# Two residual graph attention layers: additive scores, then bilinear scores

A Trainium2 kernel in raw Bass, and a series of changes to it. Each change is traced through the code, then its result is given.

The kernel runs two attention layers over N = 4096 nodes of D = 512 features, so NT = 32 row tiles, NQ = 4 quarters of QW = 1024 columns, and C = 4. Large operands are kept as pairs of fp16 halves (`V_hi` and `V_lo`, the two halves of `K`, `PT`), and each product is three accumulating matmuls in PSUM. For each row tile the vector engine masks the scores, the scalar engine takes the exponentials and the high halves, the vector engine takes the low halves, the sync queue transposes `p_nat` into `PT`, and the tensor engine multiplies by V into `ps_o`. Every engine has its own instruction stream, and only counting semaphores such as `v_lo_done`, `p_lo_done`, `pv_done` and `o_relu` order them. Much memory is shared over time: the weights lie inside `score`, `shared`, `PT`, `adj_sb` and the tail of V, and value blocks rotate over the three banks of `ps_v`.

## The inputs

The reference program's inputs, by name, type and shape:

~~~text
x: float32 [4096, 512]
adj: int32 [4096, 4096]
L0_gnn_W: float32 [512, 512]
L0_gnn_a1: float32 [512, 1]
L0_gnn_a2: float32 [512, 1]
L1_gnn_Wf: float32 [512, 512]
L1_gnn_bf: float32 [512]
L1_gnn_Wg: float32 [512, 512]
L1_gnn_bg: float32 [512]
L1_gnn_W: float32 [512, 512]
L1_gnn_bW: float32 [512]
~~~

## The kernel

This version passes the check below. Parts that the changes do not touch are left out, as marked.

~~~python
from contextlib import ExitStack
import concourse.bass as bass
from concourse import mybir
F32 = mybir.dt.float32
F16 = mybir.dt.float16
BF16 = mybir.dt.bfloat16
I32 = mybir.dt.int32
ALU = mybir.AluOpType
ACT = mybir.ActivationFunctionType
AX_X = mybir.AxisListType.X
P = 128
SLOPE = 0.2
EPS = 1e-5
H_SCALE = 2.0 ** 10
W_SCALE = 2.0 ** 12
Q_SCALE = 2.0 ** 9
S_SCALE = Q_SCALE * H_SCALE
P_SCALE = 2.0 ** 14
MASK = 9e15 * S_SCALE
def graph_layers(nc, x, adj, W0, a1, a2, Wf, bf, Wg, bg, W1, bW, out):
    N, D = x.shape
    NT = N // P
    C = D // P
    NQ = 4
    QW = N // NQ
    JQ = QW // P
    JB = 512
    NJ = N // JB
    BQ = QW // JB
    x1 = nc.dram_tensor("x1_scratch", [N, D], F32, kind="Internal").ap()
    with ExitStack() as ctx:
        def sb(name, shape, dt):
            return ctx.enter_context(nc.sbuf_tensor(name, shape, dt))
        def sem(name):
            return ctx.enter_context(nc.semaphore(name))
        V_hi = sb("V_hi", [P, NT, D], F16)
        V_lo = sb("V_lo", [P, NT, D], F16)
        K = sb("K", [P, 2, C, N], F16)
# ... lines 39 to 42 left out
        PT = sb("PT", [P, NQ, 2, JQ, P], F16)
# ... lines 44 to 69 left out
        rowsum = sb("rowsum", [P, 1], F32)
        rinv = sb("rinv", [P, 2], F32)
        def f32_rows(region):
            return region.bitcast(F32).rearrange("p (c n) -> p c n", n=D)
        K_hi, K_lo = K[:, 0], K[:, 1]
        K_blocks = K[:, :, :, :].rearrange("p s c n -> p (s c) n")
        pt_flat = PT[:, :, :, :, :].rearrange("p q s j i -> p (q s j i)")
        w_f32 = score[:, 0:C * D].rearrange("p (c n) -> p c n", c=C)
        W0_16 = pt_flat[:, 2 * C * D:4 * C * D].rearrange("p (s c n) -> p s c n", s=2, c=C)
        w1_f32 = shared[:, 0:C * D].rearrange("p (c n) -> p c n", c=C)
        W1_16 = score[:, C * D:2 * C * D].bitcast(F16).rearrange("p (s c n) -> p s c n", s=2, c=C)
        vecs = f32_rows(adj_sb[:, :, :].rearrange("p a b -> p (a b)"))
        v_tail = [V[:, NT // 2:NT, :].rearrange("p a b -> p (a b)") for V in (V_hi, V_lo)]
        wf_nat = f32_rows(v_tail[0][:, 0:2 * C * D])
        wg_nat = f32_rows(v_tail[0][:, 2 * C * D:4 * C * D])
        xin = [f32_rows(pt_flat[:, 0:2 * C * D]), f32_rows(v_tail[1][:, 2 * C * D:4 * C * D])]
        pn32 = p_nat[:, :, :, :].rearrange("p a b c -> p (a b c)").bitcast(F32)
        diag = pn32[:, 0:D]
        junk = pn32[:, D:2 * D]
# ... lines 89 to 93 left out
        h_halves = [h_nat[:, :, :]] + [t.bitcast(F16).rearrange("p (s n) -> p s n", s=2)
                                       for t in (work[:, :], xres[:, 0, :], xres[:, 1, :])]
        wl = [f32_rows(pt_flat[:, i * 2 * C * D:(i + 1) * 2 * C * D]) for i in range(2)]
        ws = p_nat[:, :, :, :].rearrange("p a b (c n) -> p a (b c) n", n=D)
        sh16 = shared[:, :].bitcast(F16).rearrange("p (m s c n) -> p m s c n", m=2, s=2, c=C)
        M_hi, M_lo = sh16[:, 0, 0], sh16[:, 0, 1]
        q_hi, q_lo = sh16[:, 1, 0], sh16[:, 1, 1]
        ps_o = [ctx.enter_context(nc.psum_tensor(f"ps_o{i}", [P, D], F32)) for i in range(2)]
        ps_q = [ctx.enter_context(nc.psum_tensor(f"ps_q{i}", [P, D], F32)) for i in range(2)]
        ps_s = [ctx.enter_context(nc.psum_tensor(f"ps_s{i}", [P, JB], F32)) for i in range(4)]
        ps_v = [[ps_q[0], ps_q[1], ps_s[3]], [ps_q[0], ps_q[1], ps_o[0]]]
        V1_M, V1_Q = 18, 24
        ps_f, ps_row, ps_col = ps_s[0], ps_s[1], ps_s[2]
        NG = NT // 4
        V_TAIL = 3 * (NG - 1) + 1
        def group_values(g):
            if isinstance(g, int) and g < 2:
                return [(n, n % 3) for n in ((0, 1, 2), (3,))[g]]
            return [(g * 3 + (k - 2), (k + 1) % 3) for k in range(3)]
        def evacuated(g):
            if not isinstance(g, int):
                return group_values(g)
            return {0: [], 1: group_values(0), 2: group_values(1) + group_values(2)}.get(g, group_values(g))
        w0_in = sem("w0_in")
        params_in = sem("params_in")
        x_in = [sem(f"x_in{i}") for i in range(8)]
        xres_in = [sem(f"xres_in{i}") for i in range(2)]
        adj_in = [sem(f"adj_in{i}") for i in range(2)]
        h0_out = [sem(f"h0_out{i}") for i in range(8)]
        h1_out = sem("h1_out")
        pt_in = [sem(f"pt_in{q}") for q in range(NQ)]
        x1_out = [sem(f"x1_out{i}") for i in range(2)]
        y_out = [sem(f"y_out{i}") for i in range(2)]
        w1_in = sem("w1_in")
        wfg_in = sem("wfg_in")
        wt_in = [sem(f"wt_in{i}") for i in range(2)]
        stood = sem("stood")
        consts = sem("consts")
        zeroed = sem("zeroed")
        tick = sem("tick")
        w_split = sem("w_split")
        w_hi_done = sem("w_hi_done")
        picks_done = sem("picks_done")
        spread_out = sem("spread_out")
# ... lines 138 to 183 left out
        def at_least(eng, semaphore, value):
            if not isinstance(value, int) or value > 0:
                eng.wait_ge(semaphore, value)
        def query_bank(g, c):
            return (ps_s[c] if isinstance(g, int) and g == 0 else ps_q[c % 2])[:, :]
        def until(eng, semaphore, value):
            if isinstance(value, int):
                at_least(eng, semaphore, value)
            else:
                eng.wait_ge(semaphore, value).then_inc(stood, 1)
        def in_threes(eng, lo, hi, body):
            with eng.Fori(lo // 3, hi // 3, 1) as three:
                for k in range(3):
                    body(three * 3 + k, k)
        def in_pairs(eng, count, body, peeled=1):
            for n in range(2 * peeled):
                body(n, n % 2)
            with eng.Fori(peeled, count // 2 - 1, 1) as pair:
                for r in range(2):
                    body(pair * 2 + r, r)
            body(count - 2, 0)
            body(count - 1, 1)
        def rows(t, n):
            return t[bass.ds(n * P, P), :]
        block = ctx.enter_context(nc.Block())
        @block.sync
        def _(sp):
            def broadcast(v):
                return v.rearrange("(a n) -> a n", a=1).broadcast_to([P, D])
            def load_x(n, r4, g2):
                sp.dma_start(xin[g2][:, r4, :], rows(x, n)).then_inc(x_in[4 * g2 + r4], 16)
            for n in range(4):
                load_x(n, n, 0)
            sp.dma_start(w_f32, W0.rearrange("(c p) n -> p c n", p=P)).then_inc(w0_in, 16)
            for i, v in enumerate((a1, a2)):
                sp.dma_start(vecs[:, i, :], broadcast(v.rearrange("a b -> (a b)"))).then_inc(w0_in, 16)
            for n in range(4):
                load_x(n + 4, n, 1)
            def group0(g, g2):
                for r in range(4):
                    n = g * 4 + r
                    until(sp, h_hi_done, n + 1)
                    until(sp, h_lo_done, n + 1)
                    if r == 0:
                        until(sp, f_ready, g - 1)
                    sp.dma_start_transpose(K_blocks[:, :, bass.ds(n * P, P)],
                                           h_halves[r].rearrange("p s n -> p (s n)")).then_inc(h0_out[4 * g2 + r], 16)
            def group0_and_x(g, g2):
# ... lines 232 to 235 left out
                if isinstance(g, int) and g == 0:
                    for i, v in enumerate((bf, bg)):
                        sp.dma_start(vecs[:, 2 + i, :], broadcast(v)).then_inc(params_in, 16)
                    sp.dma_start(wf_nat, Wf.rearrange("(c p) n -> p c n", p=P)).then_inc(params_in, 16)
                    sp.dma_start(wg_nat, Wg.rearrange("(c p) n -> p c n", p=P)).then_inc(params_in, 16)
            in_pairs(sp, NG, group0_and_x)
            sp.wait_ge(vectors_done, 1)
            def load_adj(n, q, at):
                until(sp, mask_done, at + q - 1)
                sp.dma_start(adj_sb[:, q % 2, :], adj[bass.ds(n * P, P), q * QW:(q + 1) * QW]).then_inc(adj_in[q % 2], 16)
            def transpose_p(q, at):
                until(sp, p_lo_done, at + q + 1)
                until(sp, pv_done, at - NQ + q + 1)
                sp.dma_start_transpose(PT[:, q].rearrange("p s j i -> p (s j) i"),
                                       p_nat[:, q % 2].rearrange("p s n -> p (s n)")).then_inc(pt_in[q], 16)
            def store_x1(n, r):
                until(sp, x1_done, n + 1)
                sp.dma_start(rows(x1, n), xres[:, r, :]).then_inc(x1_out[r], 16)
            def load_xres(n, r, stored):
                if stored is not None:
                    sp.wait_ge(x1_out[r], stored)
                    until(sp, h_done, NT + n - 1)
                sp.dma_start(xres[:, r, :], rows(x, n)).then_inc(xres_in[r], 16)
            def transpose_h1(n):
                until(sp, h_hi_done, NT + n + 1)
                until(sp, h_lo_done, NT + n + 1)
                sp.dma_start_transpose(K_blocks[:, :, bass.ds(n * P, P)],
                                       h_nat[:, :, :].rearrange("p s n -> p (s n)")).then_inc(h1_out, 16)
# ... lines 264 to 267 left out
            load_adj(1, 0, NQ)
            load_adj(1, 1, NQ)
            for r in range(4):
                sp.wait_ge(h0_out[4 + r], NG // 2 * 16)
            load_xres(0, 0, None)
            load_xres(1, 1, None)
            def layer0(n, r):
                early = isinstance(n, int) and n < 2
                last = isinstance(n, int) and n == NT - 1
                if last:
                    sp.wait_ge(z_done, NT * NQ)
                    sp.dma_start(w1_f32, W1.rearrange("(c p) n -> p c n", p=P)).then_inc(w1_in, 16)
                transpose_p(0, n * NQ)
                if not last:
                    load_adj(n + 1, 2, n * NQ + NQ)
                transpose_p(1, n * NQ)
                if not last:
                    load_adj(n + 1, 3, n * NQ + NQ)
                if not early:
                    store_x1(n - 2, r)
                    transpose_h1(n - 2)
                if isinstance(n, int) and n == 0:
                    sp.wait_ge(v_ready, NT)
                if last:
                    sp.dma_start(vecs[:, 2, :], bW.rearrange("(a n) -> a n", a=1).broadcast_to([P, D])).then_inc(w1_in, 16)
                    sp.dma_start(adj_sb[:, 0, :], adj[0:P, 0:QW]).then_inc(adj_in[0], 16)
                transpose_p(2, n * NQ)
                if not (isinstance(n, int) and n >= NT - 2):
                    load_adj(n + 2, 0, n * NQ + 2 * NQ)
                transpose_p(3, n * NQ)
                if not (isinstance(n, int) and n >= NT - 2):
                    load_adj(n + 2, 1, n * NQ + 2 * NQ)
                if not early:
                    load_xres(n, r, (n - r) * 8)
            in_pairs(sp, NT, layer0)
            for n in range(NT - 2, NT):
                store_x1(n, n % 2)
                transpose_h1(n)
            sp.wait_ge(pv_done, NT * NQ)
            for i, w in enumerate((Wf, Wg)):
                sp.dma_start(wl[i], w.rearrange("(c p) n -> p c n", p=P)).then_inc(wfg_in, 16)
            for i in range(2):
                sp.wait_ge(w_split, 2 + i + 1)
                for half in range(2):
                    for c in range(C):
                        sp.dma_start_transpose(sh16[:, i, half, :, c * P:(c + 1) * P],
                                               ws[:, half, c, :]).then_inc(wt_in[i], 16)
            B = NT * NQ
            sp.wait_ge(v_biased, NT)
            sp.dma_start(adj_sb[:, 1, :], adj[0:P, QW:2 * QW]).then_inc(adj_in[1], 16)
            load_adj(0, 2, B)
            load_adj(0, 3, B)
            load_adj(1, 0, B + NQ)
            load_adj(1, 1, B + NQ)
            for r in range(2):
                sp.wait_ge(x1_out[r], NT // 2 * 16)
                sp.wait_ge(h_done, 2 * NT)
                sp.dma_start(xres[:, r, :], x1[r * P:(r + 1) * P, :]).then_inc(xres_in[r], 16)
            def layer1(n, r):
# ... lines 327 to 348 left out
        def _(pool):
            nc.gpsimd.memset(ident, 0.0).then_inc(zeroed, 1)
            nc.gpsimd.memset(ones, 1.0).then_inc(consts, 1)
            nc.gpsimd.memset(mhalf[:, :], -0.5).then_inc(zeroed, 1)
# ... lines 353 to 357 left out
            def inverse_deviation(k, tiles, used):
                s = slice(0, tiles)
                until(pool, aggr_done, k + 1)
                nc.gpsimd.tensor_scalar(ve[:, s], mean_var[:, s, 1], EPS, H_SCALE ** -2,
                                        ALU.add, ALU.mult).then_inc(ve_done, 1)
                pool.wait_ge(ve_done, k + 1)
                at_least(pool, h_done, used)
# ... lines 365 to 371 left out
        def _(act):
            def split_hi(w, hi, loaded, value, done):
                act.wait_ge(loaded, value)
                nc.scalar.mul(hi, w, W_SCALE).then_inc(done, 1)
# ... lines 376 to 415 left out
            def mask(q, at):
                act.wait_ge(adj_in[q % 2], at * 8 + 16 * (q // 2 + 1))
                at_least(act, z_done, at + q - 1)
                nc.scalar.activation(mask_sb[:, q % 2, :], adj_sb[:, q % 2, :], ACT.Relu,
                                     bias=mask_bias[:, :], scale=-MASK).then_inc(mask_done, 1)
            def exp_quarter(q, at, scale):
                nc.scalar.activation(score[:, q * QW:(q + 1) * QW], score[:, q * QW:(q + 1) * QW], ACT.Exp,
                                     bias=neg_max[:, :], scale=scale,
                                     accum_out=qsum[:, q:q + 1]).then_inc(exp_done, 1)
            def p_hi(q, at):
# ... lines 426 to 428 left out
                else:
                    at_least(act, pt_in[q + 2], at * 4)
                nc.scalar.mul(p_nat[:, q % 2, 0, :], score[:, q * QW:(q + 1) * QW], P_SCALE).then_inc(p_hi_done, 1)
            def add_f1(n, q):
                s = slice(q * QW, (q + 1) * QW)
                until(act, z_done, n * NQ + q + 1)
                nc.scalar.activation(score[:, s], score[:, s], ACT.Identity,
                                     bias=f1[:, bass.ds(n, 1)]).then_inc(y_done, 1)
            def relu_out(n, r):
                act.wait_ge(pv_done, n * NQ + NQ)
                act.wait_ge(sum_chain, 2 * n + 2)
                at_least(act, h_used, n)
                nc.scalar.activation(work[:, :], ps_o[r][:, :], ACT.Relu, scale=rinv[:, r:r + 1]).then_inc(o_relu, 1)
            def norm1(n, r):
                act.wait_ge(shift_done, NG + n + 1)
                nc.scalar.activation(work[:, :], xres[:, r, :], ACT.Relu, bias=shift[:, 0:1],
                                     scale=rstd[:, 0:1]).then_inc(h_done, 1)
                act.wait_ge(h_done, NT + n + 1)
                at_least(act, h1_out, n * 16)
                nc.scalar.copy(h_nat[:, 0, :], work[:, :]).then_inc(h_hi_done, 1)
            tail = iter(range(V_TAIL + 3, NT))
            def spare(count=1):
                for _, v in zip(range(count), tail):
                    value_hi(v, v % 3)
            def layer0(n, r):
                first = isinstance(n, int) and n == 0
                early = isinstance(n, int) and n < 2
                last = isinstance(n, int) and n == NT - 1
                at = n * NQ
                if not early:
                    relu_out(n - 2, r)
                if first:
                    act.wait_ge(u_row_done, 1)
                at_least(act, sum_chain, 2 * n - 1)
                act.wait_ge(max_chain, 3 * n + 3)
                for q in range(2):
                    act.wait_ge(leaky_done, at + q + 1)
                    exp_quarter(q, at, 1.0)
                p_hi(0, at)
                if not last:
                    mask(0, at + NQ)
                if first:
                    spare()
                act.wait_ge(leaky_done, at + 3)
                exp_quarter(2, at, 1.0)
                p_hi(1, at)
                if not last:
                    mask(1, at + NQ)
                if first:
                    spare()
                act.wait_ge(leaky_done, at + 4)
                exp_quarter(3, at, 1.0)
                p_hi(2, at)
                if first:
                    spare()
                if not early:
                    norm1(n - 2, r)
                if not last:
                    mask(2, at + NQ)
                p_hi(3, at)
                if first:
                    spare()
                if not last:
                    add_f1(n + 1, 1)
                    mask(3, at + NQ)
                    add_f1(n + 1, 2)
                    add_f1(n + 1, 3)
                if first:
                    spare(NT)
# ... lines 498 to 501 left out
            value_hi(*last_values[0])
            spread_end(NG - 1)
            value_hi(*last_values[1])
            mask(2, 0)
            add_f1(0, 1)
            value_hi(*last_values[2])
            mask(3, 0)
            add_f1(0, 2)
            add_f1(0, 3)
            spare(3)
            in_pairs(act, NT, layer0)
            act.wait_ge(p_lo_done, NT * NQ)
            split_hi(w1_f32, W1_16[:, 0], w1_in, 2 * 16, w_hi_done)
            for n in range(NT - 2, NT):
                relu_out(n, n % 2)
                norm1(n, n % 2)
            def value_hi1(n, k):
                act.wait_ge(v_biased, n + 1)
                nc.scalar.copy(V_hi[:, bass.ds(n, 1), :],
                               ps_v[1][k][:, :].rearrange("p (a n) -> p a n", a=1)).then_inc(v_hi_done, 1)
            def weight_hi(i):
                act.wait_ge(wfg_in, 2 * 16)
                if i:
                    act.wait_ge(wt_in[0], 8 * 16)
                nc.scalar.mul(ws[:, 0], wl[i], W_SCALE).then_inc(w_hi_done, 1)
            def query_hi(g):
                for c in range(C):
                    act.wait_ge(q_biased, g * C + c + 1)
                    nc.scalar.copy(q_hi[:, c, :], query_bank(g, c)).then_inc(q_hi_done, 1)
            B = NT * NQ
            def relu_scores(n):
                at = B + n * NQ
                first = isinstance(n, int) and n == 0
                for q in range(NQ):
                    if not first:
                        mask(q, at)
                    act.wait_ge(p_lo_done, at - NQ + q + 1)
                    for b in range(BQ):
                        j = q * BQ + b
                        until(act, s_ready, n * NJ + j + 1)
                        nc.scalar.activation(score[:, j * JB:(j + 1) * JB], ps_s[j % 4][:, :], ACT.Relu,
                                             bias=u[:, bass.ds(n, 1)]).then_inc(s_relu, 1)
                    if first:
                        mask(q, at)
            def layer1(n, r4, queries):
                at = B + n * NQ
                act.wait_ge(sum_chain, 2 * NT + 2 * n)
                act.wait_ge(max_chain, 3 * NT + 2 * n + 2)
                for q in range(2):
                    exp_quarter(q, at, 1.0 / S_SCALE)
                p_hi(0, at)
                for q in range(2, NQ):
                    exp_quarter(q, at, 1.0 / S_SCALE)
                    p_hi(q - 1, at)
                p_hi(3, at)
                if not (isinstance(n, int) and n == NT - 1):
                    relu_scores(n + 1)
                if queries is not None:
                    query_hi(queries)
# ... lines 561 to 566 left out
            for c in range(C):
                nc.scalar.activation(M_hi[:, c, :], ps_s[c][:, :], ACT.Copy, scale=1.0 / W_SCALE).then_inc(m_hi_done, 1)
            in_threes(act, V1_M, V1_Q, value_hi1)
            query_hi(0)
# ... lines 571 to 581 left out
        def _(dve):
            ticks = [0]
            def ticked(ins):
                ins.then_inc(tick, 1)
                ticks[0] += 1
                return ticks[0]
            def split_lo(w, hi, lo):
                return nc.vector.scalar_tensor_tensor(out=lo, in0=w, scalar=W_SCALE, in1=hi,
                                                      op0=ALU.mult, op1=ALU.subtract)
            def dot(o, a, b, scale, acc):
                return nc.vector.tensor_tensor_reduce(out=o, in0=a, in1=b, scale=scale, scalar=0.0,
                                                      op0=ALU.mult, op1=ALU.add, accum_out=acc)
            def rank_one(pairs):
                t = ticks[0]
                for w, vec, scale, acc in pairs:
                    at_least(dve, tick, t)
                    t = ticked(dot(junk, w, vecs[:, vec, :], scale, acc))
                dve.wait_ge(tick, t)
# ... lines 600 to 606 left out
            def statistics0(g, g2):
                for r in range(4):
                    dve.wait_ge(x_in[4 * g2 + r], (g - g2) * 8 + 16)
                    nc.vector.bn_stats(stats[:, r, :], xin[g2][:, r, :]).then_inc(bn_done, 1)
                aggregate(g, 4, g * 4 + 4)
            def make_shift(k, tiles):
                s = slice(0, tiles)
                dve.wait_ge(rstd_done, k + 1)
                nc.vector.scalar_tensor_tensor(out=shift[:, s], in0=mean_var[:, s, 0], scalar=-1.0,
                                               in1=rstd[:, s], op0=ALU.mult, op1=ALU.mult).then_inc(shift_done, 1)
            def value_lo(n, k, scale=1.0 / W_SCALE, layer=0):
                dve.wait_ge(v_hi_done, layer * NT + n + 1)
                nc.vector.scalar_tensor_tensor(out=V_lo[:, bass.ds(n, 1), :],
                                               in0=ps_v[layer][k][:, :].rearrange("p (a n) -> p a n", a=1), scalar=scale,
                                               in1=V_hi[:, bass.ds(n, 1), :],
                                               op0=ALU.mult, op1=ALU.subtract).then_inc(v_lo_done, 1)
            def group0(g, g2):
                first = isinstance(g, int) and g == 0
                second = isinstance(g, int) and g == 1
                last = isinstance(g, int) and g == NG - 1
                for r in range(4):
                    if first and r == 2:
                        dve.wait_ge(w0_in, 3 * 16)
                        dve.wait_ge(w_hi_done, 1)
                        split_lo(w_f32, W0_16[:, 0], W0_16[:, 1]).then_inc(w_split, 1)
                    dve.wait_ge(h_hi_done, g * 4 + (r + 1))
                    nc.vector.tensor_tensor(h_halves[r][:, 1, :], h_f32[r], h_halves[r][:, 0, :],
                                            ALU.subtract).then_inc(h_lo_done, 1)
                if second:
                    for v in evacuated(1):
                        value_lo(*v)
                if not last:
                    statistics0(g + 1, 1 - g2)
                if first:
                    weight_vector0(0)
                if not last:
                    make_shift(g + 1, 4)
                if first:
                    weight_vector0(1)
                    halve_vectors0()
                if not second:
                    for v in evacuated(g):
                        value_lo(*v)
                if not (first or last) and isinstance(g, int) and g <= 3:
                    vectors1(g)
            def weight_vector0(v):
                rank_one([(w_f32[:, c, :], v, W_SCALE, vec_col[:, v, c:c + 1]) for c in range(C)])
            def halve_vectors0():
                w12_f32 = vec_col[:, 0:2, :].rearrange("p v c -> p c v")
                nc.vector.tensor_copy(w12[:, :, 0:2], w12_f32).then_inc(w12_hi, 1)
                dve.wait_ge(w12_hi, 1)
                nc.vector.tensor_tensor(w12[:, :, 2:4], w12_f32, w12[:, :, 0:2], ALU.subtract).then_inc(w12_done, 1)
                nc.vector.tensor_tensor(pick[:, :], ident[:, 0:2], ident[:, 2:4], ALU.add).then_inc(picks_done, 1)
                dve.wait_ge(picks_done, 1)
                nc.vector.tensor_scalar(pick_f2, ones[0:4, :], pick[0:4, 1:2], None, ALU.mult).then_inc(picks_done, 1)
            def vectors1(part):
                dve.wait_ge(params_in, 4 * 16)
                if part == 1:
                    rank_one([(wf_nat[:, c, :], 3, 1.0, vec_col[:, 2, c:c + 1]) for c in range(C)])
                elif part == 2:
                    rank_one([(wg_nat[:, c, :], 2, Q_SCALE, q_bias[:, c:c + 1]) for c in range(C)])
                else:
                    rank_one([(vecs[:, 2, :], 3, S_SCALE, bfbg[:, :])])
                    for c in range(C):
                        last = nc.vector.tensor_scalar(diag[:, c * P:(c + 1) * P], ident, vec_col[:, 2, c:c + 1],
                                                       None, ALU.mult)
                    last.then_inc(u_diag, 1)
                    nc.vector.memset(dots[:, :], 0.0).then_inc(vectors_done, 1)
            dve.wait_ge(consts, 4)
            statistics0(0, 0)
            make_shift(0, 4)
            in_pairs(dve, NG, group0, peeled=2)
            def masked(q, at):
                at_least(dve, p_lo_done, at - NQ + q + 1)
                until(dve, mask_done, at + q + 1)
                s = slice(q * QW, (q + 1) * QW)
                nc.vector.tensor_tensor_reduce(out=score[:, s], in0=shared[:, s], in1=mask_sb[:, q % 2, :], scale=1.0,
                                               scalar=-3e38, op0=ALU.subtract, op1=ALU.max,
                                               accum_out=qmax[:, q:q + 1]).then_inc(z_done, 1)
            def quarters_max():
                return nc.vector.reduce_max(rowmax[:, 0:1], qmax[:, :], AX_X)
            def add_f1(n):
                dve.wait_ge(z_done, n * NQ + 1)
                nc.vector.tensor_scalar(score[:, 0:QW], score[:, 0:QW], f1[:, bass.ds(n, 1)], None,
                                        ALU.add).then_inc(y0_done, 1)
            def leaky(n, q):
                s = slice(q * QW, (q + 1) * QW)
                if q == 0:
                    dve.wait_ge(y0_done, n + 1)
                else:
                    dve.wait_ge(y_done, n * (NQ - 1) + q)
                nc.vector.scalar_tensor_tensor(out=score[:, s], in0=score[:, s], scalar=SLOPE, in1=score[:, s],
                                               op0=ALU.mult, op1=ALU.max).then_inc(leaky_done, 1)
            def p_lo(q, at):
                dve.wait_ge(p_hi_done, at + q + 1)
                nc.vector.scalar_tensor_tensor(out=p_nat[:, q % 2, 1, :], in0=score[:, q * QW:(q + 1) * QW],
                                               scalar=P_SCALE, in1=p_nat[:, q % 2, 0, :],
                                               op0=ALU.mult, op1=ALU.subtract).then_inc(p_lo_done, 1)
            def row_sum(n):
                dve.wait_ge(exp_done, n * NQ + NQ)
# ... lines 707 to 709 left out
            def inverse_sum(n, r):
                dve.wait_ge(sum_chain, 2 * n + 1)
                nc.vector.reciprocal(rinv[:, r:r + 1], rowsum[:, :]).then_inc(sum_chain, 1)
            def residual0(n, r):
                dve.wait_ge(o_relu, n + 1)
                dve.wait_ge(xres_in[r], (n - r) * 8 + 16)
                nc.vector.tensor_tensor(xres[:, r, :], xres[:, r, :], work[:, :], ALU.add).then_inc(x1_done, 1)
                dve.wait_ge(x1_done, n + 1)
                nc.vector.bn_stats(stats[:, 0, :], xres[:, r, :]).then_inc(bn_done, 1)
                aggregate(NG + n, 1, n + (NT + 1))
            def products1(n):
                dve.wait_ge(h_hi_done, NT + n + 1)
                nc.vector.tensor_tensor(h_nat[:, 1, :], work[:, :], h_nat[:, 0, :], ALU.subtract).then_inc(h_lo_done, 1)
                dve.wait_ge(h_lo_done, NT + n + 1)
                dot(work[:, :], work[:, :], u_row[:, :], S_SCALE / H_SCALE, dots[:, :]).then_inc(h_used, 1)
                dve.wait_ge(h_used, n + 1)
                nc.vector.tensor_copy(u[:, bass.ds(n, 1)], dots[:, :]).then_inc(u_done, 1)
            tail = iter(range(V_TAIL + 3, NT))
            def spare(count=1):
                for _, v in zip(range(count), tail):
                    value_lo(v, v % 3)
            def layer0(n, r):
                first = isinstance(n, int) and n == 0
                early = isinstance(n, int) and n < 2
                last = isinstance(n, int) and n == NT - 1
                at = n * NQ
                if not first:
                    row_sum(n - 1)
                dve.wait_ge(z_done, at + NQ)
                quarters_max().then_inc(max_chain, 1)
                add_f1(n)
                dve.wait_ge(max_chain, 3 * n + 1)
                nc.vector.tensor_scalar(rowmax[:, 1:2], rowmax[:, 0:1], f1[:, bass.ds(n, 1)], -1.0,
                                        ALU.add, ALU.mult).then_inc(max_chain, 1)
                leaky(n, 0)
                dve.wait_ge(max_chain, 3 * n + 2)
                nc.vector.scalar_tensor_tensor(out=neg_max[:, :], in0=rowmax[:, 1:2], scalar=SLOPE,
                                               in1=rowmax[:, 1:2], op0=ALU.mult, op1=ALU.min).then_inc(max_chain, 1)
                if not first:
                    inverse_sum(n - 1, 1 - r)
                else:
                    spare()
                leaky(n, 1)
                leaky(n, 2)
                if first:
                    spare()
                leaky(n, 3)
                p_lo(0, at)
                if first:
                    spare()
                if not early:
                    residual0(n - 2, r)
                if not early:
                    make_shift(NG + n - 2, 1)
                p_lo(1, at)
                if first:
                    spare()
                if not last:
                    masked(0, at + NQ)
                p_lo(2, at)
                if first:
                    spare()
                if not last:
                    masked(1, at + NQ)
                if not early:
                    products1(n - 2)
                p_lo(3, at)
                if first:
                    spare()
                if not last:
                    masked(2, at + NQ)
                    masked(3, at + NQ)
                if first:
                    spare(NT)
# ... lines 784 to 791 left out
            masked(3, 0)
            spare()
            dve.wait_ge(u_spread, 1)
            nc.vector.tensor_copy(u_row[:, :], ps_row[:, :]).then_inc(u_row_done, 1)
            in_pairs(dve, NT, layer0)
            row_sum(NT - 1)
            inverse_sum(NT - 1, 1)
            dve.wait_ge(w1_in, 2 * 16)
            dve.wait_ge(w_hi_done, 2)
            split_lo(w1_f32, W1_16[:, 0], W1_16[:, 1]).then_inc(w_split, 1)
            t = ticked(nc.vector.tensor_scalar(vecs[:, 2, :], vecs[:, 2, :], H_SCALE, None, ALU.mult))
            dve.wait_ge(tick, t)
            for n in range(NT - 2, NT):
                residual0(n, n % 2)
                make_shift(NG + n, 1)
                products1(n)
            dve.wait_ge(u_done, NT)
            nc.vector.tensor_scalar(u[:, :], u[:, :], bfbg[:, :], None, ALU.add).then_inc(u_done, 1)
            def value1(n, k):
                dve.wait_ge(v_ready, NT + n + 1)
                nc.vector.scalar_tensor_tensor(out=ps_v[1][k][:, :], in0=ps_v[1][k][:, :], scalar=1.0 / W_SCALE,
                                               in1=vecs[:, 2, :], op0=ALU.mult, op1=ALU.add).then_inc(v_biased, 1)
                value_lo(n, k, 1.0, 1)
            def weight_lo(i):
                dve.wait_ge(w_hi_done, 3 + i)
                split_lo(wl[i], ws[:, 0], ws[:, 1]).then_inc(w_split, 1)
            def query_lo(g):
                for c in range(C):
                    dve.wait_ge(q_ready, g * C + c + 1)
                    nc.vector.tensor_scalar(query_bank(g, c), query_bank(g, c), Q_SCALE / (H_SCALE * W_SCALE),
                                            q_bias[:, c:c + 1], ALU.mult, ALU.add).then_inc(q_biased, 1)
                    dve.wait_ge(q_hi_done, g * C + c + 1)
                    nc.vector.tensor_tensor(q_lo[:, c, :], query_bank(g, c), q_hi[:, c, :],
                                            ALU.subtract).then_inc(q_lo_done, 1)
            B = NT * NQ
            def masked1(n):
                at = B + n * NQ
                for q in range(NQ):
# ... lines 830 to 832 left out
                    nc.vector.tensor_tensor_reduce(out=score[:, s], in0=score[:, s], in1=mask_sb[:, q % 2, :],
                                                   scale=1.0, scalar=-3e38, op0=ALU.subtract, op1=ALU.max,
                                                   accum_out=qmax[:, q:q + 1]).then_inc(z_done, 1)
                dve.wait_ge(z_done, at + NQ)
                quarters_max().then_inc(max_chain, 1)
                dve.wait_ge(max_chain, 3 * NT + 2 * n + 1)
                nc.vector.tensor_scalar(neg_max[:, :], rowmax[:, 0:1], -1.0 / S_SCALE, None,
                                        ALU.mult).then_inc(max_chain, 1)
            def final(n, r):
                dve.wait_ge(pv_done, B + n * NQ + NQ)
                dve.wait_ge(xres_in[r], NT // 2 * 16 + (n - r) * 8 + 16)
                nc.vector.scalar_tensor_tensor(out=xres[:, r, :], in0=ps_o[r][:, :], scalar=rinv[:, r:r + 1],
                                               in1=xres[:, r, :], op0=ALU.mult, op1=ALU.add).then_inc(y_final, 1)
            def layer1(n, r4, queries):
                for q in range(NQ):
                    p_lo(q, B + n * NQ)
                row_sum(NT + n)
                inverse_sum(NT + n, r4 % 2)
                if not (isinstance(n, int) and n == 0):
                    final(n - 1, (r4 + 1) % 2)
                if not (isinstance(n, int) and n == NT - 1):
                    masked1(n + 1)
                if queries is not None:
                    query_lo(queries)
# ... lines 857 to 861 left out
            for c in range(C):
                dve.wait_ge(m_hi_done, c + 1)
                nc.vector.scalar_tensor_tensor(out=M_lo[:, c, :], in0=ps_s[c][:, :], scalar=1.0 / W_SCALE,
                                               in1=M_hi[:, c, :], op0=ALU.mult, op1=ALU.subtract).then_inc(m_lo_done, 1)
            in_threes(dve, V1_M, V1_Q, value1)
            query_lo(0)
# ... lines 868 to 881 left out
        def _(pe):
            def product(ps, a_hi, a_lo, b_hi, b_lo, start, stop):
                nc.tensor.matmul(ps, a_hi, b_hi, start=start, stop=False)
                nc.tensor.matmul(ps, a_hi, b_lo, start=False, stop=False)
                return nc.tensor.matmul(ps, a_lo, b_hi, start=False, stop=stop)
# ... lines 887 to 894 left out
            def values(n, k, layer, W):
                at_least(pe, v_lo_done, layer * NT + n - 2)
                rows_n = bass.ds(n * P, P)
                for c in range(C):
                    done = product(ps_v[layer][k][:, :], K_hi[:, c, rows_n], K_lo[:, c, rows_n], W[:, 0, c, :], W[:, 1, c, :],
                                   c == 0, c == C - 1)
                done.then_inc(v_ready, 1)
            def values0(n, k):
                values(n, k, 0, W0_16)
            def group0(g, g2):
# ... lines 905 to 908 left out
                for r in range(4):
                    pe.wait_ge(h0_out[4 * g2 + r], (g - g2) * 8 + 16)
                    if first and r == 0:
                        pe.wait_ge(w_split, 1)
                    if first and r < 3:
                        values0(*group_values(0)[r])
# ... lines 915 to 933 left out
            values0(V_TAIL + 1, (V_TAIL + 1) % 3)
            pe.wait_ge(u_diag, 1)
            pe.wait_ge(spread_used, NG)
            nc.tensor.matmul(ps_row[:, :], ones, diag, start=True, stop=True).then_inc(u_spread, 1)
            in_threes(pe, V_TAIL + 2, NT - 2, values0)
            values0(NT - 2, 0)
            values0(NT - 1, 1)
            def weighted_values(n, r, at):
                for q in range(NQ):
                    pe.wait_ge(pt_in[q], at * 4 + 16)
                    if isinstance(at, int) and at == 0:
                        pe.wait_ge(v_lo_done, (q + 1) * JQ)
                    for j in range(q * JQ, (q + 1) * JQ):
                        last = product(ps_o[r][:, :], PT[:, q, 0, j % JQ, :], PT[:, q, 1, j % JQ, :],
                                       V_hi[:, j, :], V_lo[:, j, :], j == 0, j == NT - 1)
                    last.then_inc(pv_done, 1)
            def layer0(n, r):
                at_least(pe, o_relu, n - 1)
                weighted_values(n, r, n * NQ)
            in_pairs(pe, NT, layer0)
            pe.wait_ge(w_split, 2)
            def values1(n, k):
                pe.wait_ge(h_hi_done, NT + n + 2)
                values(n, k, 1, W1_16)
            values1(0, 0)
            values1(1, 1)
            pe.wait_ge(o_relu, NT - 1)
            values1(2, 2)
            in_threes(pe, 3, V1_M, values1)
            for i in range(2):
                pe.wait_ge(wt_in[i], 8 * 16)
            for d in range(C):
                for c in range(C):
                    k = slice(d * P, (d + 1) * P)
                    last = product(ps_s[d][:, :], sh16[:, 0, 0, c, k], sh16[:, 0, 1, c, k],
                                   sh16[:, 1, 0, c, :], sh16[:, 1, 1, c, :], c == 0, c == C - 1)
# ... lines 970 to 997 left out
            def layer1(n, r4, g, queries):
                if not (isinstance(n, int) and n == NT - 1):
                    scores(n + 1, (r4 + 1) % 4, g + 1 if r4 == 3 else g)
                if isinstance(n, int) and n == 0:
                    pe.wait_ge(v_lo_done, 2 * NT)
                if queries is not None:
                    query(queries)
                at_least(pe, y_final, n - 1)
                weighted_values(n, r4 % 2, NT * NQ + n * NQ)
# ... lines 1007 to 1013 left out
_INS = ['x', 'adj', 'L0_gnn_W', 'L0_gnn_a1', 'L0_gnn_a2', 'L1_gnn_Wf', 'L1_gnn_bf', 'L1_gnn_Wg', 'L1_gnn_bg',
        'L1_gnn_W', 'L1_gnn_bW']
def kernel(**inputs):
# ... lines 1017 to 1022 left out
    for name in _INS:
        a = _np.ascontiguousarray(inputs[name])
        arrays[f"in_{name}_dram"] = a
        args.append(nc.dram_tensor(f"in_{name}_dram", a.shape, _mybir.dt.from_np(a.dtype), kind="ExternalInput").ap())
    out = nc.dram_tensor("out_dram", inputs['x'].shape, _mybir.dt.float32, kind="ExternalOutput").ap()
# ... lines 1028 to 1031 left out
~~~

## The check

Each version is built for the chip and then run in the instruction-level simulator with its race detector on. The run must end, and the outputs must be finite and agree with the reference within bounds. A version can fail by a data race (a PSUM bank conflict among them), a semaphore race, a deadlock, NaN or inf, wrong values, a read of memory that it has not written, or a refusal by the build. The simulator fills memory that was never written with NaN and refuses most reads of bytes that still belong to an earlier tile.

## Change 1, to the kernel above

~~~diff
--- before.py
+++ after.py
@@ -274,9 +274,6 @@
             def layer0(n, r):
                 early = isinstance(n, int) and n < 2
                 last = isinstance(n, int) and n == NT - 1
-                if last:
-                    sp.wait_ge(z_done, NT * NQ)
-                    sp.dma_start(w1_f32, W1.rearrange("(c p) n -> p c n", p=P)).then_inc(w1_in, 16)
                 transpose_p(0, n * NQ)
                 if not last:
                     load_adj(n + 1, 2, n * NQ + NQ)
@@ -289,6 +286,8 @@
                 if isinstance(n, int) and n == 0:
                     sp.wait_ge(v_ready, NT)
                 if last:
+                    sp.wait_ge(z_done, NT * NQ)
+                    sp.dma_start(w1_f32, W1.rearrange("(c p) n -> p c n", p=P)).then_inc(w1_in, 16)
                     sp.dma_start(vecs[:, 2, :], bW.rearrange("(a n) -> a n", a=1).broadcast_to([P, D])).then_inc(w1_in, 16)
                     sp.dma_start(adj_sb[:, 0, :], adj[0:P, 0:QW]).then_inc(adj_in[0], 16)
                 transpose_p(2, n * NQ)
@@ -647,8 +646,8 @@
                 if not second:
                     for v in evacuated(g):
                         value_lo(*v)
-                if not (first or last) and isinstance(g, int) and g <= 3:
-                    vectors1(g)
+                if second:
+                    vectors1()
             def weight_vector0(v):
                 rank_one([(w_f32[:, c, :], v, W_SCALE, vec_col[:, v, c:c + 1]) for c in range(C)])
             def halve_vectors0():
@@ -659,19 +658,16 @@
                 nc.vector.tensor_tensor(pick[:, :], ident[:, 0:2], ident[:, 2:4], ALU.add).then_inc(picks_done, 1)
                 dve.wait_ge(picks_done, 1)
                 nc.vector.tensor_scalar(pick_f2, ones[0:4, :], pick[0:4, 1:2], None, ALU.mult).then_inc(picks_done, 1)
-            def vectors1(part):
+            def vectors1():
                 dve.wait_ge(params_in, 4 * 16)
-                if part == 1:
-                    rank_one([(wf_nat[:, c, :], 3, 1.0, vec_col[:, 2, c:c + 1]) for c in range(C)])
-                elif part == 2:
-                    rank_one([(wg_nat[:, c, :], 2, Q_SCALE, q_bias[:, c:c + 1]) for c in range(C)])
-                else:
-                    rank_one([(vecs[:, 2, :], 3, S_SCALE, bfbg[:, :])])
-                    for c in range(C):
-                        last = nc.vector.tensor_scalar(diag[:, c * P:(c + 1) * P], ident, vec_col[:, 2, c:c + 1],
-                                                       None, ALU.mult)
-                    last.then_inc(u_diag, 1)
-                    nc.vector.memset(dots[:, :], 0.0).then_inc(vectors_done, 1)
+                rank_one([(wf_nat[:, c, :], 3, 1.0, vec_col[:, 2, c:c + 1]) for c in range(C)]
+                         + [(wg_nat[:, c, :], 2, Q_SCALE, q_bias[:, c:c + 1]) for c in range(C)]
+                         + [(vecs[:, 2, :], 3, S_SCALE, bfbg[:, :])])
+                for c in range(C):
+                    last = nc.vector.tensor_scalar(diag[:, c * P:(c + 1) * P], ident, vec_col[:, 2, c:c + 1], None,
+                                                   ALU.mult)
+                last.then_inc(u_diag, 1)
+                nc.vector.memset(dots[:, :], 0.0).then_inc(vectors_done, 1)
             dve.wait_ge(consts, 4)
             statistics0(0, 0)
             make_shift(0, 4)
@@ -754,11 +750,11 @@
                 if first:
                     spare()
                 leaky(n, 3)
-                p_lo(0, at)
-                if first:
-                    spare()
                 if not early:
                     residual0(n - 2, r)
+                p_lo(0, at)
+                if first:
+                    spare()
                 if not early:
                     make_shift(NG + n - 2, 1)
                 p_lo(1, at)
@@ -941,12 +937,13 @@
             def weighted_values(n, r, at):
                 for q in range(NQ):
                     pe.wait_ge(pt_in[q], at * 4 + 16)
-                    if isinstance(at, int) and at == 0:
-                        pe.wait_ge(v_lo_done, (q + 1) * JQ)
+                    if q == NQ - 1 and isinstance(at, int) and at == 0:
+                        pe.wait_ge(v_lo_done, NT)
                     for j in range(q * JQ, (q + 1) * JQ):
                         last = product(ps_o[r][:, :], PT[:, q, 0, j % JQ, :], PT[:, q, 1, j % JQ, :],
                                        V_hi[:, j, :], V_lo[:, j, :], j == 0, j == NT - 1)
                     last.then_inc(pv_done, 1)
+            pe.wait_ge(v_lo_done, NT - 1)
             def layer0(n, r):
                 at_least(pe, o_relu, n - 1)
                 weighted_values(n, r, n * NQ)
@@ -956,8 +953,9 @@
                 pe.wait_ge(h_hi_done, NT + n + 2)
                 values(n, k, 1, W1_16)
             values1(0, 0)
+            pe.wait_ge(o_relu, NT - 1)
             values1(1, 1)
-            pe.wait_ge(o_relu, NT - 1)
+            pe.wait_ge(o_relu, NT)
             values1(2, 2)
             in_threes(pe, 3, V1_M, values1)
             for i in range(2):
~~~

The change delays the W1 load on the sync queue, gathers `vectors1` into group 1, calls `residual0` before `p_lo(0, at)`, and regroups the tensor engine's waits on `v_lo_done` and `o_relu`. Two things are to be checked: whether `v_lo_done` can reach NT - 1 before any `weighted_values` runs, and whether `vectors1` in group 1 finds its parameters loaded and `junk` and `diag` free.

`weighted_values` signals only `pv_done`. In row 0 `transpose_p` asks for `pv_done` at -4 + q + 1, at most 0, which `at_least` drops, and `relu_out` first runs in row 2. The vector engine's `tail` yields blocks 25 to 31, and its printed `spare` calls reach block 30, the 31st `value_lo`, after `p_lo(2, at)` of row 0. No printed wait before that needs `pv_done`, so 31 is reached. Quarters 0 to 2 read blocks up to 23; quarter 3 waits for 32, which the `spare` after `p_lo(3, at)` supplies.

`params_in` gets 4 × 16 from loads issued in group 0, and the kernel already waited for 64 at this point of group 1. `wf_nat` and `wg_nat` lie in `V_hi` blocks 16 to 31; `values0` of block 16 needs `v_lo_done` at 14, which the vector queue gives after group 1. `rank_one` chains its nine writes of `junk` through `tick`. `diag` is the 512 columns before `junk`, and `p_hi` does not write `p_nat` before `u_row_done`, which follows the matmul that reads `diag`.

The moved W1 load still waits for `z_done` at 128, so `shared` is free. `residual0(n - 2, r)` needs `relu_out(n - 2, r)`, which stands at the head of the scalar engine's row n and whose waits on `pv_done`, `sum_chain` and `h_used` are met by rows before n, so `p_lo(0, at)` may follow it. `relu_out(31, 1)`, which raises `o_relu` to NT, waits for nothing that `values1` gives.

Verdict: it passes the check.

Result: the version passed the check.

## Change 2, on top of change 1

~~~diff
--- before.py
+++ after.py
@@ -937,13 +937,12 @@
             def weighted_values(n, r, at):
                 for q in range(NQ):
                     pe.wait_ge(pt_in[q], at * 4 + 16)
-                    if q == NQ - 1 and isinstance(at, int) and at == 0:
-                        pe.wait_ge(v_lo_done, NT)
+                    if isinstance(at, int) and at == 0:
+                        pe.wait_ge(v_lo_done, (q + 1) * JQ)
                     for j in range(q * JQ, (q + 1) * JQ):
                         last = product(ps_o[r][:, :], PT[:, q, 0, j % JQ, :], PT[:, q, 1, j % JQ, :],
                                        V_hi[:, j, :], V_lo[:, j, :], j == 0, j == NT - 1)
                     last.then_inc(pv_done, 1)
-            pe.wait_ge(v_lo_done, NT - 1)
             def layer0(n, r):
                 at_least(pe, o_relu, n - 1)
                 weighted_values(n, r, n * NQ)
@@ -953,9 +952,8 @@
                 pe.wait_ge(h_hi_done, NT + n + 2)
                 values(n, k, 1, W1_16)
             values1(0, 0)
+            values1(1, 1)
             pe.wait_ge(o_relu, NT - 1)
-            values1(1, 1)
-            pe.wait_ge(o_relu, NT)
             values1(2, 2)
             in_threes(pe, 3, V1_M, values1)
             for i in range(2):
~~~

The change replaces the tensor engine's up-front wait on `v_lo_done` with one wait per quarter, and leaves a single `o_relu` wait among the first three `values1` calls, for NT - 1, placed after `values1(1, 1)`. Two things are to be checked: whether (q + 1) * JQ covers every `V_hi` and `V_lo` block that quarter q reads, and whether each bank of `ps_v[1]` has been fully read before `values1` first writes it.

JQ is 8, and quarter q reads blocks 8q to 8q + 7 of `V_hi` and `V_lo`. The vector engine's printed calls take the blocks in ascending order; each `value_lo` waits for `v_hi_done` at n + 1 and then adds one to `v_lo_done`. Counts of 8, 16, 24 and 32 therefore cover both halves of every block that the quarter reads. Row 0 accumulates in `ps_o[0]`, which is not in `ps_v[0]`, so starting it while late blocks are unsplit overwrites nothing.

`ps_v[1]` is `ps_q[0]`, `ps_q[1]`, `ps_o[0]`. The first two last held blocks 30 and 31, whose reads end with the 31st and 32nd `value_lo`. The tensor engine already waited for 32 in quarter 3 of row 0, and the Trainium skill's page "TensorE: Matmul & The Clock Gate" states that matmuls start in program order, so `values1(0, 0)` and `values1(1, 1)` come after those reads.

`ps_o[0]` last held row 30. `relu_out(30, 0)` reads it and brings `o_relu` to 31, the count that stands before `values1(2, 2)`. Row 31 lies in `ps_o[1]`, which `values1` never writes.

Verdict: it passes the check.

Result: the version passed the check.

## Change 3, on top of change 1

This one passes the check and is taken as given; a later change starts from it.

~~~diff
--- before.py
+++ after.py
@@ -76,7 +76,6 @@
         pt_flat = PT[:, :, :, :, :].rearrange("p q s j i -> p (q s j i)")
         w_f32 = score[:, 0:C * D].rearrange("p (c n) -> p c n", c=C)
         W0_16 = pt_flat[:, 2 * C * D:4 * C * D].rearrange("p (s c n) -> p s c n", s=2, c=C)
-        w1_f32 = shared[:, 0:C * D].rearrange("p (c n) -> p c n", c=C)
         W1_16 = score[:, C * D:2 * C * D].bitcast(F16).rearrange("p (s c n) -> p s c n", s=2, c=C)
         vecs = f32_rows(adj_sb[:, :, :].rearrange("p a b -> p (a b)"))
         v_tail = [V[:, NT // 2:NT, :].rearrange("p a b -> p (a b)") for V in (V_hi, V_lo)]
@@ -100,8 +99,8 @@
         q_hi, q_lo = sh16[:, 1, 0], sh16[:, 1, 1]
         ps_o = [ctx.enter_context(nc.psum_tensor(f"ps_o{i}", [P, D], F32)) for i in range(2)]
         ps_q = [ctx.enter_context(nc.psum_tensor(f"ps_q{i}", [P, D], F32)) for i in range(2)]
+        ps_v = [[ps_o[0], ps_o[1], ps_q[0]], [ps_q[0], ps_o[0], ps_o[1]]]
         ps_s = [ctx.enter_context(nc.psum_tensor(f"ps_s{i}", [P, JB], F32)) for i in range(4)]
-        ps_v = [[ps_q[0], ps_q[1], ps_s[3]], [ps_q[0], ps_q[1], ps_o[0]]]
         V1_M, V1_Q = 18, 24
         ps_f, ps_row, ps_col = ps_s[0], ps_s[1], ps_s[2]
         NG = NT // 4
@@ -285,11 +284,6 @@
                     transpose_h1(n - 2)
                 if isinstance(n, int) and n == 0:
                     sp.wait_ge(v_ready, NT)
-                if last:
-                    sp.wait_ge(z_done, NT * NQ)
-                    sp.dma_start(w1_f32, W1.rearrange("(c p) n -> p c n", p=P)).then_inc(w1_in, 16)
-                    sp.dma_start(vecs[:, 2, :], bW.rearrange("(a n) -> a n", a=1).broadcast_to([P, D])).then_inc(w1_in, 16)
-                    sp.dma_start(adj_sb[:, 0, :], adj[0:P, 0:QW]).then_inc(adj_in[0], 16)
                 transpose_p(2, n * NQ)
                 if not (isinstance(n, int) and n >= NT - 2):
                     load_adj(n + 2, 0, n * NQ + 2 * NQ)
@@ -299,6 +293,10 @@
                 if not early:
                     load_xres(n, r, (n - r) * 8)
             in_pairs(sp, NT, layer0)
+            sp.wait_ge(p_lo_done, NT * NQ)
+            sp.dma_start(w_f32, W1.rearrange("(c p) n -> p c n", p=P)).then_inc(w1_in, 16)
+            sp.wait_ge(mask_done, NT * NQ)
+            sp.dma_start(vecs[:, 2, :], bW.rearrange("(a n) -> a n", a=1).broadcast_to([P, D])).then_inc(w1_in, 16)
             for n in range(NT - 2, NT):
                 store_x1(n, n % 2)
                 transpose_h1(n)
@@ -313,7 +311,8 @@
                                                ws[:, half, c, :]).then_inc(wt_in[i], 16)
             B = NT * NQ
             sp.wait_ge(v_biased, NT)
-            sp.dma_start(adj_sb[:, 1, :], adj[0:P, QW:2 * QW]).then_inc(adj_in[1], 16)
+            for q in range(2):
+                sp.dma_start(adj_sb[:, q, :], adj[0:P, q * QW:(q + 1) * QW]).then_inc(adj_in[q], 16)
             load_adj(0, 2, B)
             load_adj(0, 3, B)
             load_adj(1, 0, B + NQ)
@@ -507,10 +506,9 @@
             mask(3, 0)
             add_f1(0, 2)
             add_f1(0, 3)
-            spare(3)
+            spare(2)
             in_pairs(act, NT, layer0)
-            act.wait_ge(p_lo_done, NT * NQ)
-            split_hi(w1_f32, W1_16[:, 0], w1_in, 2 * 16, w_hi_done)
+            split_hi(w_f32, W1_16[:, 0], w1_in, 2 * 16, w_hi_done)
             for n in range(NT - 2, NT):
                 relu_out(n, n % 2)
                 norm1(n, n % 2)
@@ -530,18 +528,14 @@
             B = NT * NQ
             def relu_scores(n):
                 at = B + n * NQ
-                first = isinstance(n, int) and n == 0
                 for q in range(NQ):
-                    if not first:
-                        mask(q, at)
+                    mask(q, at)
                     act.wait_ge(p_lo_done, at - NQ + q + 1)
                     for b in range(BQ):
                         j = q * BQ + b
                         until(act, s_ready, n * NJ + j + 1)
                         nc.scalar.activation(score[:, j * JB:(j + 1) * JB], ps_s[j % 4][:, :], ACT.Relu,
                                              bias=u[:, bass.ds(n, 1)]).then_inc(s_relu, 1)
-                    if first:
-                        mask(q, at)
             def layer1(n, r4, queries):
                 at = B + n * NQ
                 act.wait_ge(sum_chain, 2 * NT + 2 * n)
@@ -621,7 +615,6 @@
                                                op0=ALU.mult, op1=ALU.subtract).then_inc(v_lo_done, 1)
             def group0(g, g2):
                 first = isinstance(g, int) and g == 0
-                second = isinstance(g, int) and g == 1
                 last = isinstance(g, int) and g == NG - 1
                 for r in range(4):
                     if first and r == 2:
@@ -631,9 +624,6 @@
                     dve.wait_ge(h_hi_done, g * 4 + (r + 1))
                     nc.vector.tensor_tensor(h_halves[r][:, 1, :], h_f32[r], h_halves[r][:, 0, :],
                                             ALU.subtract).then_inc(h_lo_done, 1)
-                if second:
-                    for v in evacuated(1):
-                        value_lo(*v)
                 if not last:
                     statistics0(g + 1, 1 - g2)
                 if first:
@@ -643,10 +633,9 @@
                 if first:
                     weight_vector0(1)
                     halve_vectors0()
-                if not second:
-                    for v in evacuated(g):
-                        value_lo(*v)
-                if second:
+                for v in evacuated(g):
+                    value_lo(*v)
+                if isinstance(g, int) and g == 1:
                     vectors1()
             def weight_vector0(v):
                 rank_one([(w_f32[:, c, :], v, W_SCALE, vec_col[:, v, c:c + 1]) for c in range(C)])
@@ -747,14 +736,12 @@
                     spare()
                 leaky(n, 1)
                 leaky(n, 2)
+                leaky(n, 3)
                 if first:
                     spare()
-                leaky(n, 3)
                 if not early:
                     residual0(n - 2, r)
                 p_lo(0, at)
-                if first:
-                    spare()
                 if not early:
                     make_shift(NG + n - 2, 1)
                 p_lo(1, at)
@@ -794,7 +781,7 @@
             inverse_sum(NT - 1, 1)
             dve.wait_ge(w1_in, 2 * 16)
             dve.wait_ge(w_hi_done, 2)
-            split_lo(w1_f32, W1_16[:, 0], W1_16[:, 1]).then_inc(w_split, 1)
+            split_lo(w_f32, W1_16[:, 0], W1_16[:, 1]).then_inc(w_split, 1)
             t = ticked(nc.vector.tensor_scalar(vecs[:, 2, :], vecs[:, 2, :], H_SCALE, None, ALU.mult))
             dve.wait_ge(tick, t)
             for n in range(NT - 2, NT):
~~~

## Change 4, on top of change 2

~~~diff
--- before.py
+++ after.py
@@ -747,14 +747,12 @@
                     spare()
                 leaky(n, 1)
                 leaky(n, 2)
+                leaky(n, 3)
                 if first:
                     spare()
-                leaky(n, 3)
                 if not early:
                     residual0(n - 2, r)
                 p_lo(0, at)
-                if first:
-                    spare()
                 if not early:
                     make_shift(NG + n - 2, 1)
                 p_lo(1, at)
@@ -794,7 +792,7 @@
             inverse_sum(NT - 1, 1)
             dve.wait_ge(w1_in, 2 * 16)
             dve.wait_ge(w_hi_done, 2)
-            split_lo(w1_f32, W1_16[:, 0], W1_16[:, 1]).then_inc(w_split, 1)
+            split_lo(w_f32, W1_16[:, 0], W1_16[:, 1]).then_inc(w_split, 1)
             t = ticked(nc.vector.tensor_scalar(vecs[:, 2, :], vecs[:, 2, :], H_SCALE, None, ALU.mult))
             dve.wait_ge(tick, t)
             for n in range(NT - 2, NT):
~~~

The change moves one vector-engine `spare` call after `leaky(n, 3)`, drops the one after `p_lo(0, at)`, and makes the W1 `split_lo` read `w_f32` instead of `w1_f32`. Two things are to be checked: whether the remaining `spare` calls bring `v_lo_done` to every count the tensor engine waits for, and whether `w_f32` holds W1 when `split_lo` reads it.

The vector engine's `tail` yields blocks 25 to 31. The printed `spare` calls take 25 before the loop, 26 before `leaky(n, 1)`, 27 after `leaky(n, 3)`, then 28, 29 and 30 after `p_lo(1, at)` to `p_lo(3, at)`; `spare(NT)` takes 31. `values0(NT - 1, 1)` needs `v_lo_done` at 29, which block 28 gives, and quarter 3 of row 0 needs 32, which block 31 gives. All counts are reached.

`w_f32` is `score[:, 0:C * D]`, columns 0 to 2047. The sync queue loads W1 into `w1_f32`, which lies in `shared`, and no printed DMA puts W1 into `score`. After row 31 those columns hold the exponentials E that `exp_quarter` wrote for quarters 0 and 1.

`split_hi` still reads `w1_f32`, so `W1_16[:, 0]` is W1 × 2^12 in fp16. `split_lo` then computes E × 2^12 minus that half. Up to rounding, the two halves add up to E × 2^12, so `values1` multiplies `K_hi` by E instead of W1. The vector engine had already waited for these exponentials, so nothing races, and E is at most 1, so all likely stays finite: layer 1's values are simply wrong.

Verdict: it gives wrong values.

Result: the version gave wrong values.

~~~text
output 0 (4096, 512): relative error 1.226e+00 (under 2e-2 is asked for); farthest at (2219, 68): 9.483328819274902 for -0.46910718083381653
~~~

## Change 5, on top of change 3

~~~diff
--- before.py
+++ after.py
@@ -76,6 +76,7 @@
         pt_flat = PT[:, :, :, :, :].rearrange("p q s j i -> p (q s j i)")
         w_f32 = score[:, 0:C * D].rearrange("p (c n) -> p c n", c=C)
         W0_16 = pt_flat[:, 2 * C * D:4 * C * D].rearrange("p (s c n) -> p s c n", s=2, c=C)
+        w1_f32 = shared[:, 0:C * D].rearrange("p (c n) -> p c n", c=C)
         W1_16 = score[:, C * D:2 * C * D].bitcast(F16).rearrange("p (s c n) -> p s c n", s=2, c=C)
         vecs = f32_rows(adj_sb[:, :, :].rearrange("p a b -> p (a b)"))
         v_tail = [V[:, NT // 2:NT, :].rearrange("p a b -> p (a b)") for V in (V_hi, V_lo)]
@@ -99,9 +100,9 @@
         q_hi, q_lo = sh16[:, 1, 0], sh16[:, 1, 1]
         ps_o = [ctx.enter_context(nc.psum_tensor(f"ps_o{i}", [P, D], F32)) for i in range(2)]
         ps_q = [ctx.enter_context(nc.psum_tensor(f"ps_q{i}", [P, D], F32)) for i in range(2)]
-        ps_v = [[ps_o[0], ps_o[1], ps_q[0]], [ps_q[0], ps_o[0], ps_o[1]]]
         ps_s = [ctx.enter_context(nc.psum_tensor(f"ps_s{i}", [P, JB], F32)) for i in range(4)]
-        V1_M, V1_Q = 18, 24
+        ps_v = [[ps_q[0], ps_q[1], ps_s[3]], [ps_q[0], ps_q[1], ps_o[0]]]
+        V1_M, V1_Q, V1_S = 18, 24, 28
         ps_f, ps_row, ps_col = ps_s[0], ps_s[1], ps_s[2]
         NG = NT // 4
         V_TAIL = 3 * (NG - 1) + 1
@@ -123,7 +124,9 @@
         pt_in = [sem(f"pt_in{q}") for q in range(NQ)]
         x1_out = [sem(f"x1_out{i}") for i in range(2)]
         y_out = [sem(f"y_out{i}") for i in range(2)]
+        bw_done = sem("bw_done")
         w1_in = sem("w1_in")
+        w1_moved = sem("w1_moved")
         wfg_in = sem("wfg_in")
         wt_in = [sem(f"wt_in{i}") for i in range(2)]
         stood = sem("stood")
~~~

The change defines `w1_f32`, `V1_S`, `bw_done` and `w1_moved` without using them, and moves the `ps_v` banks to `ps_q`, `ps_s[3]` and, in layer 1, `ps_o[0]`. Two things are to be checked: whether `ps_q` and `ps_s[3]` are free of other users while `values0` accumulates there, and whether the existing `v_lo_done` and `o_relu` waits order every reuse of the new `ps_v[1]` banks.

`ps_f`, `ps_row` and `ps_col` name `ps_s[0]` to `ps_s[2]`, so `ps_s[3]` is outside them. The other printed users of `ps_q` and `ps_s[3]`, `query_bank`, `relu_scores` and the products into `ps_s[d]` with their copies, belong to layer 1. Within layer 0, `values` for block n waits for `v_lo_done` at n - 2, so block n - 3 on the same bank has been read by `value_lo`, which itself waited for the scalar engine's copy. Row 0's `ps_o[0]` now holds no layer-0 value block.

In layer 1, `values1(0, 0)` and `values1(1, 1)` write `ps_q[0]` and `ps_q[1]`, last used by blocks 30 and 31. The tensor engine passed `v_lo_done` 32 in row 0, so both were read. `values1(2, 2)` writes `ps_o[0]`, last used by row 30; `o_relu` 31 marks its read, and the wait there is for 32. Later blocks wait for NT + n - 2.

The `query` call in `layer1`, into `ps_q` for every group but 0, and the layer-1 `weighted_values` in `ps_o[0]` stand behind the wait for `v_lo_done` at 2 * NT. The new names `w1_f32`, `V1_S`, `bw_done` and `w1_moved` have no printed user.

Verdict: it passes the check.

Result: the version passed the check.

## Change 6, to the kernel above

~~~diff
--- before.py
+++ after.py
@@ -941,12 +941,13 @@
             def weighted_values(n, r, at):
                 for q in range(NQ):
                     pe.wait_ge(pt_in[q], at * 4 + 16)
-                    if isinstance(at, int) and at == 0:
-                        pe.wait_ge(v_lo_done, (q + 1) * JQ)
+                    if q == NQ - 1 and isinstance(at, int) and at == 0:
+                        pe.wait_ge(v_lo_done, NT)
                     for j in range(q * JQ, (q + 1) * JQ):
                         last = product(ps_o[r][:, :], PT[:, q, 0, j % JQ, :], PT[:, q, 1, j % JQ, :],
                                        V_hi[:, j, :], V_lo[:, j, :], j == 0, j == NT - 1)
                     last.then_inc(pv_done, 1)
+            pe.wait_ge(v_lo_done, NT - 1)
             def layer0(n, r):
                 at_least(pe, o_relu, n - 1)
                 weighted_values(n, r, n * NQ)
@@ -956,8 +957,9 @@
                 pe.wait_ge(h_hi_done, NT + n + 2)
                 values(n, k, 1, W1_16)
             values1(0, 0)
+            pe.wait_ge(o_relu, NT - 1)
             values1(1, 1)
-            pe.wait_ge(o_relu, NT - 1)
+            pe.wait_ge(o_relu, NT)
             values1(2, 2)
             in_threes(pe, 3, V1_M, values1)
             for i in range(2):
~~~

The change makes the tensor engine wait for `v_lo_done` at NT - 1 before layer 0 and NT at its last quarter, and for `o_relu` at NT - 1 and NT before `values1(1, 1)` and `values1(2, 2)`. Two things are to be checked: whether `v_lo_done` can reach NT - 1 before any `weighted_values` runs, and whether `o_relu` can reach NT with only `values1(0, 0)` and `values1(1, 1)` issued.

The vector engine's printed `spare` calls take block 28 after `p_lo(0, at)` of row 0, 29 after `p_lo(1, at)`, 30 after `p_lo(2, at)` and 31 after `p_lo(3, at)`. `weighted_values` signals only `pv_done`, and in row 0 `transpose_p` asks for it at no more than 0, which `at_least` drops; `relu_out` begins in row 2. Nothing printed on the way to block 30 waits for the tensor engine's row products, so `v_lo_done` reaches 31 and layer 0 starts. Quarters 0 to 2 read blocks 0 to 23, and quarter 3 waits for 32.

`o_relu` becomes 32 by `relu_out(31, 1)`. That waits for `pv_done` 128, whose matmuls precede `values1` on the tensor queue, for `sum_chain` 64 from `inverse_sum(NT - 1, 1)`, and for `h_used` 31 from `products1(30)`. `products1(30)` needs `norm1(30, 0)` and `residual0(30, 0)`, which need `o_relu` 31. `value1` and `value_hi1`, the users of layer-1 blocks, stand after all of these on their own queues.

So a tensor engine stopped at either `o_relu` wait holds up nothing that raises `o_relu`. The waits also cover `ps_o[0]`, which `values1(2, 2)` overwrites.

Verdict: it passes the check.

Result: the version passed the check.
